# A change to a kernel

A Trainium2 kernel in raw Bass. Each change is traced through the code before it is run; then its result is given, and at the end why.

## The inputs

From the reference program:

~~~python
kernel_name = 'mk_xattn_ffn_d1_seqx_r4_a1f975'
~~~

The reference program's inputs, by name, type and shape:

~~~text
x: float32 [4, 512, 512]
ctx_1024: float32 [4, 512, 256]
L0_xattn_Wq: float32 [512, 512]
L0_xattn_bq: float32 [512]
L0_xattn_Wk: float32 [256, 512]
L0_xattn_bk: float32 [512]
L0_xattn_Wv: float32 [256, 512]
L0_xattn_bv: float32 [512]
L0_xattn_Wkv_dca: float32 [256, 1024]
L0_xattn_bkv_dca: float32 [1024]
L0_xattn_qn_w: float32 [32]
L0_xattn_qn_b: float32 [32]
L0_xattn_kn_w: float32 [32]
L0_xattn_kn_b: float32 [32]
L0_xattn_kn_dca_w: float32 [32]
L0_xattn_kn_dca_b: float32 [32]
L0_xattn_Wo: float32 [512, 512]
L0_xattn_bo: float32 [512]
L0_ffn_gate_w: float32 [64, 512]
L0_ffn_w_gate: float32 [64, 352, 512]
L0_ffn_w_up: float32 [64, 352, 512]
L0_ffn_w_down: float32 [64, 512, 352]
L0_ffn_sh_gate: float32 [704, 512]
L0_ffn_sh_up: float32 [704, 512]
L0_ffn_sh_down: float32 [512, 704]
~~~

## The kernel

This version passes the check below. Parts that the changes do not touch are left out, as marked.

~~~python
from contextlib import ExitStack
import concourse.bass as bass
from concourse import mybir
ALU = mybir.AluOpType
ACT = mybir.ActivationFunctionType
F32 = mybir.dt.float32
F32R = mybir.dt.float32r
I32 = mybir.dt.int32
AX = mybir.AxisListType.X
P = 128
NB, S, D = 4, 512, 512
DY = 256
H, HD = 16, 32
DCA = 16
MAIN = S - DCA
T = S // P
DC, YC = D // P, DY // P
E, F, FS, TOPK = 64, 352, 704, 6
N = NB * S
CAP = 2 * ((N * TOPK + E - 1) // E)
CB = CAP // P
NF = 3
FCH = [(0, 128), (128, 128), (256, 96)]
SHARED = FS // F
NO_ROW = float(1 << 20)
SC = HD ** -0.5
class Signal:
    def __init__(self, sem, per, first=0):
        self.sem, self.per, self.first = sem, per, first
    def value(self, turn, n):
        return turn * self.per + (n + self.first)
def bc(ap, shape):
    return ap.broadcast_to(shape)
def attention_phase(nc, ins, out, hbuf, table, kvd, over):
    with ExitStack() as ctx:
        def sb(name, shape, dt=F32):
            return ctx.enter_context(nc.sbuf_tensor(name, shape, dt))
        def sem(name):
            return ctx.enter_context(nc.semaphore(name))
        def sig(name, per, first=0):
            return Signal(sem(name), per, first)
        ps = ctx.enter_context(nc.psum_tensor("ps_a", [P, 8, 512], F32))
# ... lines 43 to 60 left out
        ident = sb("ident", [P, P])
# ... lines 62 to 105 left out
        def rowvec(v):
            return v.rearrange("(a n) -> a n", a=1)
        ND = NB * DCA
# ... lines 109 to 174 left out
            def centre(dve, ap, groups):
                g = ap.rearrange("p (g d) -> p g d", d=HD)
                dve.tensor_reduce(sums[:, 0:groups], g, AX, ALU.add)
                dve.drain()
                dve.tensor_scalar(sums[:, 0:groups], sums[:, 0:groups], 1.0 / HD, None, ALU.mult)
                dve.drain()
                dve.tensor_tensor(g, g, bc(sums[:, 0:groups].unsqueeze(2), [P, groups, HD]), ALU.subtract)
                dve.drain()
# ... lines 183 to 185 left out
                def cut(hi, lo, src):
                    dve.tensor_copy(hi, src)
                    dve.drain()
                    dve.tensor_tensor(lo, src, hi.bitcast(F32), ALU.subtract)
# ... lines 190 to 215 left out
            def _(act):
                act.wait_ge(consts_done, 2)
                act.wait_ge(pe_pre, 1)
                for h in range(H):
                    act.activation(ks[96:128, h, :], kt[96:128, 3, :], ACT.Copy)
                act.drain().then_inc(act_pre, 1)
            @block.tensor
            def _(pe):
                pe.wait_ge(dve_pre, 2)
                for c in range(2):
                    passes = [(a, w, y) for a, w in ((cd_hi, wd_hi), (cd_hi, wd_lo), (cd_lo, wd_hi))
                              for y in range(YC)]
                    for i, (a, w, y) in enumerate(passes):
                        last = pe.matmul(ps[0:ND, c, :], a[:, y, :], w[:, y, c * D:(c + 1) * D],
                                         start=i == 0, stop=i == len(passes) - 1)
                last.then_inc(pe_pre, 1)
# ... lines 232 to 277 left out
        passed = sem("passed")
        def give_first(eng, name):
            for s in given[name]:
                eng.sem_inc(s.sem, 1)
        HI_LO = lambda a_hi, a_lo, b_hi, b_lo: ((a_hi, b_hi), (a_hi, b_lo), (a_lo, b_hi))
        PROJ, TRB, STB, POB = 4, 6, 4, 7
# ... lines 284 to 396 left out
                    def maxima(h):
                        dve.wait_ge(score_ready.sem, score_ready.value(b, h + 1))
                        if h >= 2:
                            dve.wait_ge(nmT_ready.sem, nmT_ready.value(b, h - 1))
                        dve.tensor_reduce(nmax[:, h % 2, :, 0], ps[:, 0:T, 0:MAIN], AX, ALU.max, negate=True)
                        dve.tensor_reduce(nmax[:, h % 2, :, 1], ps[:, 0:T, MAIN:S], AX, ALU.max, negate=True)
                        dve.drain().then_inc(nmax_ready.sem, 1)
# ... lines 404 to 421 left out
                    def residual(t):
                        dve.wait_ge(att_ready.sem, att_ready.value(b, t + 1))
                        dve.tensor_tensor(x[:, t, :], ps[:, PROJ + t % 2, :], x[:, t, :], ALU.add).then_inc(x1_ready.sem, 1)
                        dve.drain()
# ... lines 426 to 496 left out
            def take(act, b, u):
                for g in (0, 2):
                    act.wait_ge(st_ready.sem, st_ready.value(b, 4 * u + g + 1))
                    dst = (qs if u < T else ks)[0:96, 4 * g:4 * g + 4, (u % T) * P:(u % T + 1) * P]
                    act.activation(dst, ps[0:96, g, :].rearrange("p (h n) -> p h n", n=P), ACT.Copy).then_inc(st_act.sem, 1)
# ... lines 502 to 563 left out
                def transpose_rows(b, ready, of, base):
                    for c in range(DC):
                        for t in range(T):
                            if c == 0:
                                ready(t)
                            last = pe.transpose(ps[:, c, t * P:(t + 1) * P], of[:, t, c * P:(c + 1) * P], ident[:])
                        last.then_inc(tr_ready.sem, 1)
                def product(dst, m, t, pairs, chunks, done):
                    steps = [(l, r, c) for l, r in pairs for c in range(chunks)]
                    for i, (l, r, c) in enumerate(steps):
                        last = pe.matmul(dst, l[:, c, t * P:t * P + m], r[:, c, :],
                                         start=i == 0, stop=i == len(steps) - 1)
                    last.then_inc(done.sem, 1)
# ... lines 577 to 619 left out
                    def scores(h):
                        for t in range(T):
                            last = pe.matmul(ps[:, t, :], qs[0:96, h, t * P:(t + 1) * P], ks[0:96, h, :], start=True, stop=True)
                        last.then_inc(score_ready.sem, 1)
                    def weigh(h, t):
                        prow = prob[:, h % 2, :, t * P:(t + 1) * P]
                        o = t * 2 * (HD + 1)
                        pe.matmul(ps[:, POB, o:o + 2 * (HD + 1)], prow[:, T - 1, :],
                                  v_last[:, h].rearrange("p c d -> p (c d)"), start=True, stop=False)
                        for c in range(T - 1):
                            last = pe.matmul(ps[:, POB, o:o + HD + 1], prow[:, c, :], v_main[:, c, h, :],
                                             start=False, stop=c == T - 2)
                        return last
# ... lines 633 to 684 left out
            def _(pool):
                pool.iota(number[:, 0:1], [[P, 1]], base=0, channel_multiplier=1,
                          allow_small_or_imprecise_dtypes=True)
                pool.iota(place[:], [[1, E]], base=0, channel_multiplier=0,
                          allow_small_or_imprecise_dtypes=True).then_inc(numbered, 1)
            @block.tensor
            def _(pe):
                pe.matmul(ps[0:E, 0, 0:1], carry[:, T, :], ones[:, 0:1], start=True, stop=True).then_inc(counted, 1)
                pe.wait_ge(marked, 1)
                pe.matmul(ps[0:E, 1, 0:1], upper[0:E, 0:E], is_over, start=True, stop=True).then_inc(ranked, 1)
                pe.wait_ge(marked, 2)
                pe.wait_ge(numbered, 1)
                pe.matmul(ps[0:1, 2, 0:E], number[0:E, 0:1], marks, start=True, stop=True)
                pe.matmul(ps[0:1, 2, E:E + 1], ones[0:E, 0:1], is_over, start=True, stop=True).then_inc(listed, 1)
# ... lines 699 to 711 left out
class Item:
    def __init__(self, pair, q, total, first):
        self.pair, self.q, self.total, self.first = pair, q, total, first
    def __add__(self, n):
        return Item(self.pair, self.q + n, self.total, self.first)
    def __sub__(self, n):
        return self + -n
    @property
    def e(self):
        return self.pair * 2 + self.q
    @property
    def parity(self):
        return self.q % 2
    @property
    def turn(self):
        return self.pair + self.q // 2
    @property
    def exists(self):
        return not isinstance(self.pair, int) or 0 <= self.e < self.total
    @property
    def shared(self):
        return self.first if not isinstance(self.pair, int) else self.e < SH_ITEMS
TOKEN_BLOCKS = N // (2 * P)
SH_ITEMS = SHARED * TOKEN_BLOCKS
ITEMS = SH_ITEMS + E
class NetworkBuffers:
    def __init__(self, nc, ctx):
        def sb(name, shape, dt=F32):
            return ctx.enter_context(nc.sbuf_tensor(name, shape, dt))
        nb = 2
        self.ps = ctx.enter_context(nc.psum_tensor("ps_c", [P, 8, 512], F32))
        self.raw_gu = sb("raw_gu", [P, 2, 2, DC * F])
        self.raw_d = sb("raw_d", [P, 2, NF, D])
        self.gu_hi, self.gu_lo = (sb(n, [P, 2, 2, DC, F], F32R) for n in ("gu_hi", "gu_lo"))
        self.d_hi, self.d_lo = (sb(n, [P, 2, NF, D], F32R) for n in ("d_hi", "d_lo"))
        self.xg = sb("xg", [P, 2, nb, D])
        self.xt_hi, self.xt_lo = (sb(n, [P, 2, DC, nb * P], F32R) for n in ("xt_hi", "xt_lo"))
        self.sg, self.h = sb("sg", [P, 2, nb * P]), sb("h", [P, 2, nb * P])
        self.h_hi, self.h_lo = (sb(n, [P, 2, NF, nb * P], F32R) for n in ("h_hi", "h_lo"))
        self.y = sb("y", [P, 2, nb, D])
        self.ids_g, self.ids_s = sb("ids_g", [P, 2, nb], I32), sb("ids_s", [P, 2, nb], I32)
        self.wsl = sb("wsl", [P, 2, nb])
        self.sg3, self.h3 = sb("sg3", [P, NF, P]), sb("h3", [P, NF, P])
        self.ids3, self.wsl3 = sb("ids3", [P, 2], I32), sb("wsl3", [P, 2])
        self.ident = sb("ident_c", [P, P])
        self.slots = sb("slots", [P, E * CB, 2])
        self.ids = sb("ids", [P, E * CB], I32)
        self.w = sb("w", [P, E * CB])
        self.sh_ids = sb("sh_ids", [P, SH_ITEMS * 2], I32)
        self.sh_w = sb("sh_w", [P, SH_ITEMS * 2])
class Pipeline:
    def __init__(self, nc, ctx):
        def sig(what, per):
            return Signal(ctx.enter_context(nc.semaphore(f"net_{what}")), per)
        def pair_of(what, per):
            return [sig(f"{what}{p}", per) for p in range(2)]
        nb = 2
        self.gu_in, self.d_in = pair_of("gu_in", 16), pair_of("d_in", 32)
        self.rows_in = pair_of("rows_in", 16 * nb)
        self.added = sig("added", 16 * nb)
        self.gu_hi, self.gu_lo = sig("gu_hi", 2), sig("gu_lo", 2)
        self.d_hi, self.d_lo = sig("d_hi", 1), sig("d_lo", 1)
        self.xt_ready = sig("xt_ready", DC)
        self.xt_hi, self.xt_lo = sig("xt_hi", DC), sig("xt_lo", DC)
        self.gu_ready = sig("gu_ready", NF)
        self.sg_ready = sig("sg_ready", NF)
        self.h_ready = sig("h_ready", NF)
        self.h_hi, self.h_lo = sig("h_hi", NF), sig("h_lo", NF)
        self.w_ready = sig("w_ready", 1)
        self.y_ready = sig("y_ready", nb)
        self.y_taken = sig("y_taken", nb)
        self.g_copied, self.s_copied = sig("g_copied", 1), sig("s_copied", 1)
        self.passed = ctx.enter_context(nc.semaphore("net_passed"))
        self.tab_in, self.ids_made, self.w_made, self.consts = (
            ctx.enter_context(nc.semaphore(f"net_{n}")) for n in ("tab_in", "ids_made", "w_made", "consts"))
LAST = ITEMS - 1
def item_blocks(nc, B, S, ins, table, hbuf, out):
    nb = 2
    W = nb * P
    ps = B.ps
    sets = 3
    XT0, GU0, Y0 = 0, 2, 5
    (gu_in, d_in, rows_in, added, gu_hi, gu_lo, d_hi, d_lo, xt_ready, xt_hi, xt_lo, gu_ready, sg_ready, h_ready,
     h_hi, h_lo, w_ready, y_ready, y_taken, g_copied, s_copied, passed) = (
# ... lines 796 to 798 left out
    def drive(eng, before, slot, after):
        shared_pairs, pairs = SH_ITEMS // 2, ITEMS // 2
        def peeled(pair):
            for q in range(2):
                slot(Item(pair, q, ITEMS, None))
        before(Item(0, 0, ITEMS, None))
        peeled(0)
        with eng.Fori(1, shared_pairs - 1) as pair:
            for q in range(2):
                slot(Item(pair, q, ITEMS, True))
        peeled(shared_pairs - 1)
        peeled(shared_pairs)
        with eng.Fori(shared_pairs + 1, pairs - 1) as pair:
            for q in range(2):
                slot(Item(pair, q, ITEMS, False))
        peeled(pairs - 1)
        after(Item(pairs - 1, 1, ITEMS, None))
    none = lambda item: None
    def gu_rows(it):
        if it.shared:
            return ins["sh_gu"][bass.ds(it.e // TOKEN_BLOCKS, 1)].rearrange("a p n -> p (a n)")
        return ins["w_gu"][bass.ds(it.e - SH_ITEMS, 1)].rearrange("a p n -> p (a n)")
    def d_rows(it):
        if it.shared:
            return ins["sh_d"][bass.ds(it.e // TOKEN_BLOCKS, 1)].rearrange("a f n -> (a f) n")
        return ins["w_d"][bass.ds(it.e - SH_ITEMS, 1)].rearrange("a f n -> (a f) n")
    def slots_of(it, shared, routed):
        return shared[:, bass.ds(it.e * nb, nb)] if it.shared else routed[:, bass.ds((it.e - SH_ITEMS) * CB, nb)]
    def gu_banks(c, m):
        bank = ps[0:m, GU0 + c % sets]
        return bank[:, 0:W], bank[:, W:2 * W]
    def chunk(item, c, back):
        n = c - back
        return item + n // NF, n % NF
    def sync_program(sp):
        def load(it):
            p = it.parity
            if (it - 2).exists:
                sp.wait_ge(gu_lo.sem, gu_lo.value((it - 2).e, 2))
            sp.dma_start(B.raw_gu[:, p].rearrange("p a n -> p (a n)"), gu_rows(it)).then_inc(gu_in[p].sem, 16)
            if (it - 2).exists:
                sp.wait_ge(d_lo.sem, d_lo.value((it - 2).e, 1))
            src = d_rows(it)
            sp.dma_start(B.raw_d[:, p, 0:2, :], src[0:2 * P, :].rearrange("(c p) n -> p c n", p=P)).then_inc(d_in[p].sem, 16)
            sp.dma_start(B.raw_d[0:FCH[2][1], p, 2, :], src[2 * P:F, :]).then_inc(d_in[p].sem, 16)
        def slot(it):
            load(it)
            if isinstance(it.pair, int) and it.e == 1:
                sp.dma_start(B.slots[:].rearrange("p n c -> p (n c)"),
                             table.rearrange("(p n) c -> p (n c)", p=P)).then_inc(S.tab_in, 16)
        drive(sp, none, slot, none)
    def gather(pool, it):
        if not it.exists:
            return
        p = it.parity
        if (it - 2).exists:
            pool.wait_ge(rows_in[p].sem, rows_in[p].value((it - 2).turn, 16 * nb))
        if isinstance(it.pair, int) and it.e == SH_ITEMS:
            pool.wait_ge(S.ids_made, 1)
        pool.tensor_copy(B.ids_g[:, p, 0:nb], slots_of(it, B.sh_ids, B.ids)).then_inc(g_copied.sem, 1)
        if (it - 2).exists:
            pool.wait_ge(xt_ready.sem, xt_ready.value((it - 2).e, DC))
        pool.wait_ge(g_copied.sem, g_copied.value(it.e, 1))
        pool.sem_inc(passed, 1)
        for k in range(nb):
            pool.indirect_dma_start(
                out=B.xg[:, p, k, :], out_offset=None, in_=hbuf,
                in_offset=bass.IndirectOffsetOnAxis(B.ids_g[:, p, k:k + 1], 0),
                bounds_check=N - 1, oob_is_err=False).then_inc(rows_in[p].sem, 16)
    def scatter(pool, it):
        if not it.exists:
# ... lines 870 to 883 left out
        def before(it):
            pool.iota(B.sh_ids[:], [[0, SHARED], [P, 2 * TOKEN_BLOCKS]], base=0, channel_multiplier=1)
            pool.memset(B.xg[:], 0.0)
            pool.memset(B.sh_w[:], 1.0)
            pool.memset(B.ident[:], 0.0)
            pool.drain()
            pool.affine_select(out=B.ident[:], in_=B.ident[:], compare_op=ALU.not_equal, fill=1.0,
                               base=0, pattern=[[-1, P]], channel_multiplier=1)
            pool.drain().then_inc(S.consts, 2)
            gather(pool, it)
            gather(pool, it + 1)
        def slot(it):
            gather(pool, it + 2)
            scatter(pool, it - 1)
        def after(it):
            tail()
            scatter(pool, it)
            pool.wait_ge(added.sem, added.value(it.e, 16 * nb))
# ... lines 902 to 931 left out
        src = ps[:, XT0 + c % 2, 0:W]
# ... lines 933 to 940 left out
    def scalar_program(act, tail):
        def before(it):
            cut_gu(act, it, 0, True)
            cut_gu(act, it, 1, True)
            for c in range(DC):
                cut_x(act, it, c, True)
        def silu(it, c):
            m = FCH[c][1]
            act.wait_ge(gu_ready.sem, gu_ready.value(it.e, c + 1))
            j, n = chunk(it, c, 2)
            if j.exists:
                act.wait_ge(h_ready.sem, h_ready.value(j.e, n + 1))
            act.activation(B.sg[0:m, (it.parity * NF + c) % 2, 0:W], gu_banks(c, m)[0], ACT.Silu).then_inc(sg_ready.sem, 1)
        def high(it, c):
            m = FCH[c][1]
            act.wait_ge(h_ready.sem, h_ready.value(it.e, c + 1))
            if c == 0 and (it - 2).exists:
                act.wait_ge(y_ready.sem, y_ready.value((it - 2).e, nb))
            act.activation(B.h_hi[0:m, it.parity, c, 0:W], B.h[0:m, (it.parity * NF + c) % 2, 0:W], ACT.Copy).then_inc(h_hi.sem, 1)
# ... lines 960 to 974 left out
        def results(it):
            if not it.exists:
                return
            act.wait_ge(w_ready.sem, w_ready.value(it.e, 1))
            if (it - 2).exists:
                act.wait_ge(added.sem, added.value((it - 2).e, 16 * nb))
            for k in range(nb):
                act.wait_ge(y_ready.sem, y_ready.value(it.e, k + 1))
                act.activation(B.y[:, it.parity, k, :], ps[:, Y0 + k % 2, :], ACT.Copy,
                                          scale=B.wsl[:, it.parity, k:k + 1]).then_inc(y_taken.sem, 1)
        def after(it):
            tail()
            results(it)
        drive(act, before, slot, after)
    def vector_program(dve):
        def before(it):
            cut_gu(dve, it, 0, False)
            cut_gu(dve, it, 1, False)
            for c in range(DC):
                cut_x(dve, it, c, False)
            dve.wait_ge(S.tab_in, 16)
            dve.tensor_copy(B.ids[:], B.slots[:, :, 0]).then_inc(S.ids_made, 1)
            dve.tensor_copy(B.w[:], B.slots[:, :, 1]).then_inc(S.w_made, 1)
            dve.wait_ge(S.consts, 2)
        def mix(it, c):
            m = FCH[c][1]
            dve.wait_ge(sg_ready.sem, sg_ready.value(it.e, c + 1))
            j, n = chunk(it, c, 2)
            if j.exists:
                dve.wait_ge(h_hi.sem, h_hi.value(j.e, n + 1))
            b = (it.parity * NF + c) % 2
            dve.tensor_tensor(B.h[0:m, b, 0:W], B.sg[0:m, b, 0:W], gu_banks(c, m)[1], ALU.mult).then_inc(h_ready.sem, 1)
        def rest(it, c):
            m = FCH[c][1]
            dve.wait_ge(h_hi.sem, h_hi.value(it.e, c + 1))
            dve.tensor_tensor(B.h_lo[0:m, it.parity, c, 0:W], B.h[0:m, (it.parity * NF + c) % 2, 0:W],
                                      B.h_hi[0:m, it.parity, c, 0:W].bitcast(F32), ALU.subtract).then_inc(h_lo.sem, 1)
        def slot(it):
            if (it - 2).exists:
                dve.wait_ge(y_taken.sem, y_taken.value((it - 2).e, nb))
            if isinstance(it.pair, int) and it.e == SH_ITEMS:
                dve.wait_ge(S.w_made, 1)
# ... lines 1017 to 1031 left out
    def tensor_program(pe, tail):
        def transpose_chunk(it, c):
            if not it.exists:
                return
            if c == 0:
                pe.wait_ge(rows_in[it.parity].sem, rows_in[it.parity].value(it.turn, 16 * nb))
            j, n = (it, c - 2) if c >= 2 else (it - 1, c + 2)
            if j.exists:
                pe.wait_ge(xt_lo.sem, xt_lo.value(j.e, n + 1))
            for k in range(nb):
                last = pe.transpose(ps[:, XT0 + c % 2, k * P:(k + 1) * P],
                                    B.xg[:, it.parity, k, c * P:(c + 1) * P], B.ident[:])
            last.then_inc(xt_ready.sem, 1)
        def gate_up(it, c):
            o, m = FCH[c]
            p = it.parity
            if c == 0:
                pe.wait_ge(gu_lo.sem, gu_lo.value(it.e, 2))
                pe.wait_ge(xt_lo.sem, xt_lo.value(it.e, DC))
            j, n = chunk(it, c, sets)
            if j.exists:
                pe.wait_ge(h_ready.sem, h_ready.value(j.e, n + 1))
            for half in range(2):
                steps = [(w, x, d) for w, x in ((B.gu_hi, B.xt_hi), (B.gu_hi, B.xt_lo), (B.gu_lo, B.xt_hi))
                         for d in range(DC)]
                for i, (w, x, d) in enumerate(steps):
                    last = pe.matmul(gu_banks(c, m)[half], w[:, p, half, d, o:o + m], x[:, p, d, 0:W],
                                     start=i == 0, stop=i == len(steps) - 1)
            last.then_inc(gu_ready.sem, 1)
        def down(it):
            if not it.exists:
                return
            p = it.parity
            pe.wait_ge(d_lo.sem, d_lo.value(it.e, 1))
            pe.wait_ge(h_lo.sem, h_lo.value(it.e, NF))
            for k in range(nb):
                if (it - 1).exists:
                    pe.wait_ge(y_taken.sem, y_taken.value((it - 1).e, k + 1))
                steps = [(h, w, c) for h, w in ((B.h_hi, B.d_hi), (B.h_hi, B.d_lo), (B.h_lo, B.d_hi))
                         for c in range(NF)]
                for i, (h, w, c) in enumerate(steps):
                    m = FCH[c][1]
                    last = pe.matmul(ps[:, Y0 + k % 2, :], h[0:m, p, c, k * P:(k + 1) * P], w[0:m, p, c, :],
                                     start=i == 0, stop=i == len(steps) - 1)
                last.then_inc(y_ready.sem, 1)
        def before(it):
            pe.wait_ge(S.consts, 2)
            for c in range(DC):
                transpose_chunk(it, c)
        def slot(it):
            gate_up(it, 0)
            transpose_chunk(it + 1, 0)
            transpose_chunk(it + 1, 1)
            gate_up(it, 1)
            transpose_chunk(it + 1, 2)
            transpose_chunk(it + 1, 3)
            gate_up(it, 2)
            down(it - 1)
        def after(it):
            tail()
            down(it)
        drive(pe, before, slot, after)
    return dict(sync=sync_program, gpsimd=pool_program, scalar=scalar_program,
                vector=vector_program, tensor=tensor_program)
def third_blocks(nc, ctx, B, S, over, ins, hbuf, out):
    nb = 2
    ps = B.ps
    XT0, GU0, Y0 = 0, 2, 5
    def sig(what, per, first=0):
        return Signal(ctx.enter_context(nc.semaphore(f"third_{what}")), per, first)
    gu_in, d_in = sig("gu_in", 16), sig("d_in", 32)
    rows_in = sig("rows_in", 16)
    added = sig("added", 16)
    ids_copied, w_copied = sig("ids_copied", 1), sig("w_copied", 1)
    xt_ready, xt_hi, xt_lo = sig("xt_ready", 1), sig("xt_hi", 1), sig("xt_lo", 1)
    gu_hi, gu_lo = sig("gu_hi", 2), sig("gu_lo", 2)
    d_hi, d_lo = sig("d_hi", 1), sig("d_lo", 1)
    gu_ready, sg_ready = sig("gu_ready", NF), sig("sg_ready", NF)
    h_ready, h_hi, h_lo = sig("h_ready", NF), sig("h_hi", NF), sig("h_lo", NF)
    y_ready, y_taken = sig("y_ready", 1), sig("y_taken", 1)
    passed = ctx.enter_context(nc.semaphore("third_passed"))
    def xt_bank(p):
        return ps[:, XT0 + p, :].rearrange("p (c n) -> p c n", c=DC)
    def xt(p):
        return B.xt_hi[:, p, :, 0:P], B.xt_lo[:, p, :, 0:P]
    def gate(c):
        return ps[0:FCH[c][1], GU0 + c, 0:P]
    def up(c):
        return ps[0:FCH[c][1], GU0 + c, P:2 * P]
    def half_h(p, c):
        m = FCH[c][1]
        return B.h_hi[0:m, p, c, 0:P], B.h_lo[0:m, p, c, 0:P]
    def each(eng, body):
        LONG = N * TOPK // (2 * P + 1)
        many = eng.value_load(over[0:1, E:E + 1], min_val=0, max_val=E)
        with eng.Fori(0, (LONG + 1) // 2) as pair:
            for q in range(2):
                j = pair * 2 + q
                with eng.If(many > j):
                    body(j, q)
    def expert(eng, j):
        return eng.value_load(over[0:1, bass.ds(j, 1)], min_val=0, max_val=E - 1)
    def sync(sp):
        def load(e, p):
            src = ins["w_d"][bass.ds(e, 1)].rearrange("a f n -> (a f) n")
            sp.dma_start(B.raw_gu[:, p].rearrange("p a n -> p (a n)"),
                         ins["w_gu"][bass.ds(e, 1)].rearrange("a p n -> p (a n)")).then_inc(gu_in.sem, 16)
            sp.dma_start(B.raw_d[:, p, 0:2, :], src[0:2 * P, :].rearrange("(c p) n -> p c n", p=P)).then_inc(d_in.sem, 16)
            sp.dma_start(B.raw_d[0:FCH[2][1], p, 2, :], src[2 * P:F, :]).then_inc(d_in.sem, 16)
        sp.wait_ge(S.gu_lo.sem, S.gu_lo.value(LAST, 2))
        sp.wait_ge(S.d_lo.sem, S.d_lo.value(LAST, 1))
        load(expert(sp, 0), 0)
        def body(j, p):
            e = expert(sp, j + 1)
            sp.wait_ge(gu_lo.sem, gu_lo.value(j, 2))
            sp.wait_ge(d_lo.sem, d_lo.value(j, 1))
            load(e, 1 - p)
        each(sp, body)
    def gather(pool, j, p):
        e = expert(pool, j)
        pool.tensor_copy(B.wsl3[:, p:p + 1], B.w[:, bass.ds(e * CB + 2, 1)]).then_inc(w_copied.sem, 1)
        pool.tensor_copy(B.ids3[:, p:p + 1], B.ids[:, bass.ds(e * CB + 2, 1)]).then_inc(ids_copied.sem, 1)
        pool.wait_ge(ids_copied.sem, ids_copied.value(j, 1))
        pool.sem_inc(passed, 1)
        pool.indirect_dma_start(
            out=B.xg[:, p, 0, :], out_offset=None, in_=hbuf,
            in_offset=bass.IndirectOffsetOnAxis(B.ids3[:, p:p + 1], 0),
            bounds_check=N - 1, oob_is_err=False).then_inc(rows_in.sem, 16)
    def gpsimd_first(pool):
        pool.wait_ge(S.xt_ready.sem, S.xt_ready.value(LAST, DC))
        gather(pool, 0, 0)
    def gpsimd(pool):
        def body(j, p):
            pool.wait_ge(xt_ready.sem, xt_ready.value(j, 1))
            gather(pool, j + 1, 1 - p)
            pool.wait_ge(y_taken.sem, y_taken.value(j, 1))
            pool.sem_inc(passed, 1)
            pool.indirect_dma_start(
                out=out, out_offset=bass.IndirectOffsetOnAxis(B.ids3[:, p:p + 1], 0),
                in_=B.y[:, p, 0, :], in_offset=None, bounds_check=N - 1, oob_is_err=False,
                compute_op=ALU.add).then_inc(added.sem, 16)
            pool.wait_ge(added.sem, added.value(j, 16))
            pool.sem_inc(passed, 1)
        each(pool, body)
    def act_gu(act, j, p, half):
        act.activation(B.gu_hi[:, p, half], B.raw_gu[:, p, half].rearrange("p (c f) -> p c f", c=DC),
                       ACT.Copy).then_inc(gu_hi.sem, 1)
    def act_d(act, j, p):
        act.wait_ge(d_in.sem, d_in.value(j, 32))
        act.activation(B.d_hi[0:P, p, 0:2], B.raw_d[0:P, p, 0:2], ACT.Copy)
        act.activation(B.d_hi[0:96, p, 2], B.raw_d[0:96, p, 2], ACT.Copy).then_inc(d_hi.sem, 1)
    def act_x(act, j, p):
        act.wait_ge(xt_ready.sem, xt_ready.value(j, 1))
        act.activation(xt(p)[0], xt_bank(p), ACT.Copy).then_inc(xt_hi.sem, 1)
    def scalar_first(act):
        act.wait_ge(gu_in.sem, gu_in.value(0, 16))
        act.wait_ge(S.gu_ready.sem, S.gu_ready.value(LAST - 1, NF))
        act_gu(act, 0, 0, 0)
        act_gu(act, 0, 0, 1)
        act_x(act, 0, 0)
        act.wait_ge(S.y_ready.sem, S.y_ready.value(LAST - 1, nb))
        act_d(act, 0, 0)
    def scalar(act):
        act.wait_ge(S.y_ready.sem, S.y_ready.value(LAST, nb))
        act.wait_ge(S.added.sem, S.added.value(LAST, 16 * nb))
        def silu(j, c):
            act.wait_ge(gu_ready.sem, gu_ready.value(j, c + 1))
            act.activation(B.sg3[0:FCH[c][1], c, :], gate(c), ACT.Silu).then_inc(sg_ready.sem, 1)
        def high(j, p, c):
            act.wait_ge(h_ready.sem, h_ready.value(j, c + 1))
            act.activation(half_h(p, c)[0], B.h3[0:FCH[c][1], c, :], ACT.Copy).then_inc(h_hi.sem, 1)
        def body(j, p):
            act.wait_ge(gu_in.sem, gu_in.value(j + 1, 16))
            act_gu(act, j + 1, 1 - p, 0)
            silu(j, 0)
            high(j, p, 0)
            act_gu(act, j + 1, 1 - p, 1)
            act_x(act, j + 1, 1 - p)
            silu(j, 1)
            high(j, p, 1)
            act_d(act, j + 1, 1 - p)
            silu(j, 2)
            high(j, p, 2)
            act.wait_ge(y_ready.sem, y_ready.value(j, 1))
            act.wait_ge(w_copied.sem, w_copied.value(j, 1))
            act.activation(B.y[:, p, 0, :], ps[:, Y0 + p, :], ACT.Copy, scale=B.wsl3[:, p:p + 1]).then_inc(y_taken.sem, 1)
        each(act, body)
    def dve_gu(dve, j, p, half):
        dve.wait_ge(gu_hi.sem, gu_hi.value(j, half + 1))
        dve.tensor_tensor(B.gu_lo[:, p, half], B.raw_gu[:, p, half].rearrange("p (c f) -> p c f", c=DC),
                          B.gu_hi[:, p, half].bitcast(F32), ALU.subtract).then_inc(gu_lo.sem, 1)
    def dve_x(dve, j, p):
        dve.wait_ge(xt_hi.sem, xt_hi.value(j, 1))
        dve.tensor_tensor(xt(p)[1], xt_bank(p), xt(p)[0].bitcast(F32), ALU.subtract).then_inc(xt_lo.sem, 1)
    def dve_d(dve, j, p):
        dve.wait_ge(d_hi.sem, d_hi.value(j, 1))
        dve.tensor_tensor(B.d_lo[:, p, 0:2], B.raw_d[:, p, 0:2], B.d_hi[:, p, 0:2].bitcast(F32), ALU.subtract)
        dve.tensor_tensor(B.d_lo[0:96, p, 2], B.raw_d[0:96, p, 2], B.d_hi[0:96, p, 2].bitcast(F32),
                          ALU.subtract).then_inc(d_lo.sem, 1)
    def vector(dve):
        dve_gu(dve, 0, 0, 0)
        dve_gu(dve, 0, 0, 1)
        dve_x(dve, 0, 0)
        dve_d(dve, 0, 0)
        def mix(j, c):
            m = FCH[c][1]
            dve.wait_ge(sg_ready.sem, sg_ready.value(j, c + 1))
            dve.tensor_tensor(B.h3[0:m, c, :], B.sg3[0:m, c, :], up(c), ALU.mult).then_inc(h_ready.sem, 1)
        def rest(j, p, c):
            dve.wait_ge(h_hi.sem, h_hi.value(j, c + 1))
            hh, hl = half_h(p, c)
            dve.tensor_tensor(hl, B.h3[0:FCH[c][1], c, :], hh.bitcast(F32), ALU.subtract).then_inc(h_lo.sem, 1)
        def body(j, p):
            dve_gu(dve, j + 1, 1 - p, 0)
            mix(j, 0)
            rest(j, p, 0)
            dve_gu(dve, j + 1, 1 - p, 1)
            dve_x(dve, j + 1, 1 - p)
            mix(j, 1)
            rest(j, p, 1)
            dve_d(dve, j + 1, 1 - p)
            mix(j, 2)
            rest(j, p, 2)
        each(dve, body)
    def rows_turned(pe, j, p):
        pe.wait_ge(rows_in.sem, rows_in.value(j, 16))
        for c in range(DC):
            last = pe.transpose(ps[:, XT0 + p, c * P:(c + 1) * P], B.xg[:, p, 0, c * P:(c + 1) * P], B.ident[:])
        last.then_inc(xt_ready.sem, 1)
    def tensor_first(pe):
        pe.wait_ge(S.xt_lo.sem, S.xt_lo.value(LAST, DC))
        rows_turned(pe, 0, 0)
    def tensor(pe):
        pe.wait_ge(S.h_ready.sem, S.h_ready.value(LAST, NF))
        pe.wait_ge(S.y_taken.sem, S.y_taken.value(LAST, nb))
        def gate_up(j, p, c):
            o, m = FCH[c]
            for half, dst in enumerate((gate(c), up(c))):
                steps = [(w, x, d) for w, x in ((B.gu_hi, xt(p)[0]), (B.gu_hi, xt(p)[1]), (B.gu_lo, xt(p)[0]))
                         for d in range(DC)]
                for i, (w, x, d) in enumerate(steps):
                    last = pe.matmul(dst, w[:, p, half, d, o:o + m], x[:, d, :],
                                     start=i == 0, stop=i == len(steps) - 1)
            last.then_inc(gu_ready.sem, 1)
        def body(j, p):
            pe.wait_ge(gu_lo.sem, gu_lo.value(j, 2))
            pe.wait_ge(xt_lo.sem, xt_lo.value(j, 1))
            gate_up(j, p, 0)
            rows_turned(pe, j + 1, 1 - p)
            gate_up(j, p, 1)
            gate_up(j, p, 2)
            pe.wait_ge(d_lo.sem, d_lo.value(j, 1))
            pe.wait_ge(h_lo.sem, h_lo.value(j, NF))
            steps = [(w, a, c) for w, a in ((B.d_hi, 0), (B.d_lo, 0), (B.d_hi, 1)) for c in range(NF)]
            for i, (w, a, c) in enumerate(steps):
                last = pe.matmul(ps[:, Y0 + p, :], half_h(p, c)[a], w[0:FCH[c][1], p, c, :],
                                 start=i == 0, stop=i == len(steps) - 1)
            last.then_inc(y_ready.sem, 1)
        each(pe, body)
    return dict(sync=sync, gpsimd_first=gpsimd_first, gpsimd=gpsimd, scalar_first=scalar_first, scalar=scalar,
                vector=vector, tensor_first=tensor_first, tensor=tensor)
def network_phase(nc, ins, out, hbuf, table, over):
    with ExitStack() as ctx:
        B = NetworkBuffers(nc, ctx)
        S = Pipeline(nc, ctx)
# ... lines 1297 to 1301 left out
            def _(sp):
                items["sync"](sp)
                thirds["sync"](sp)
            @block.gpsimd
            def _(pool):
                items["gpsimd"](pool, lambda: thirds["gpsimd_first"](pool))
                thirds["gpsimd"](pool)
            @block.scalar
            def _(act):
                items["scalar"](act, lambda: thirds["scalar_first"](act))
                thirds["scalar"](act)
            @block.vector
            def _(dve):
                items["vector"](dve)
                thirds["vector"](dve)
            @block.tensor
            def _(pe):
                items["tensor"](pe, lambda: thirds["tensor_first"](pe))
                thirds["tensor"](pe)
def program(nc, ins, out):
    with ExitStack() as ctx:
        over = ctx.enter_context(nc.sbuf_tensor("over", [P, E + 1], I32))
        hbuf = nc.dram_tensor("h2_rows", [N, D], F32, kind="Internal").ap()
        table = nc.dram_tensor("slot_table", [E * CAP, 2], F32, kind="Internal").ap()
        kvd = nc.dram_tensor("kv_dca", [NB * DCA, 2 * D], F32, kind="Internal").ap()
        attention_phase(nc, ins, out, hbuf, table, kvd, over)
        network_phase(nc, ins, out, hbuf, table, over)
def kernel(x, ctx_1024, L0_xattn_Wq, L0_xattn_bq, L0_xattn_Wk, L0_xattn_bk, L0_xattn_Wv, L0_xattn_bv,
# ... lines 1330 to 1338 left out
    ctx_t = np.asarray(ctx_1024).transpose(0, 2, 1)
    def gate_up(gate, up):
        w = np.stack([gate, up], 1).reshape(-1, 2, F, DC, P)
        return c(w.transpose(0, 4, 1, 3, 2).reshape(-1, P, 2 * DC * F))
# ... lines 1343 to 1349 left out
        w_gu=gate_up(np.asarray(L0_ffn_w_gate), np.asarray(L0_ffn_w_up)),
# ... lines 1351 to 1354 left out
    ins = {k: nc.dram_tensor(f"in_{k}", a.shape, mybir.dt.from_np(a.dtype), kind="ExternalInput").ap()
           for k, a in arrays.items()}
    out = nc.dram_tensor("out_0", (NB, S, D), F32, kind="ExternalOutput").ap()
# ... lines 1358 to 1361 left out
~~~

## The check

Each version is built for the chip and then run in the instruction-level simulator with its race detector on. The run must end, and the outputs must be finite and agree with the reference within bounds. A version can fail by a data race, a semaphore race, a deadlock, NaN or inf, wrong values, a read of memory that it has not written, or a refusal by the build. The simulator fills memory that was never written with NaN and refuses most reads of bytes that still belong to an earlier tile.

## Change 1, to the kernel above

~~~diff
--- before.py
+++ after.py
@@ -752,7 +752,8 @@
         self.ids_g, self.ids_s = sb("ids_g", [P, 2, nb], I32), sb("ids_s", [P, 2, nb], I32)
         self.wsl = sb("wsl", [P, 2, nb])
         self.sg3, self.h3 = sb("sg3", [P, NF, P]), sb("h3", [P, NF, P])
-        self.ids3, self.wsl3 = sb("ids3", [P, 2], I32), sb("wsl3", [P, 2])
+        self.ids3, self.ids3s = sb("ids3", [P, 2], I32), sb("ids3s", [P, 2], I32)
+        self.wsl3 = sb("wsl3", [P, 2])
         self.ident = sb("ident_c", [P, P])
         self.slots = sb("slots", [P, E * CB, 2])
         self.ids = sb("ids", [P, E * CB], I32)
@@ -1093,15 +1094,32 @@
         drive(pe, before, slot, after)
     return dict(sync=sync_program, gpsimd=pool_program, scalar=scalar_program,
                 vector=vector_program, tensor=tensor_program)
+class Third:
+    def __init__(self, pair, q):
+        self.pair, self.q = pair, q
+    def __add__(self, n):
+        return Third(self.pair, self.q + n)
+    @property
+    def p(self):
+        return self.q % 2
+    @property
+    def turn(self):
+        return self.pair + self.q // 2
+    @property
+    def j(self):
+        return self.pair * 2 + self.q
+FIRST = Third(0, 0)
 def third_blocks(nc, ctx, B, S, over, ins, hbuf, out):
     nb = 2
     ps = B.ps
     XT0, GU0, Y0 = 0, 2, 5
     def sig(what, per, first=0):
         return Signal(ctx.enter_context(nc.semaphore(f"third_{what}")), per, first)
-    gu_in, d_in = sig("gu_in", 16), sig("d_in", 32)
+    gu_in, d_in = ([sig(f"{what}{p}", per) for p in range(2)] for what, per in (("gu_in", 16), ("d_in", 32)))
     rows_in = sig("rows_in", 16)
     added = sig("added", 16)
+    y_free = sig("y_free", 1, first=1)
+    s_copied = sig("s_copied", 1)
     ids_copied, w_copied = sig("ids_copied", 1), sig("w_copied", 1)
     xt_ready, xt_hi, xt_lo = sig("xt_ready", 1), sig("xt_hi", 1), sig("xt_lo", 1)
     gu_hi, gu_lo = sig("gu_hi", 2), sig("gu_lo", 2)
@@ -1123,168 +1141,186 @@
         return B.h_hi[0:m, p, c, 0:P], B.h_lo[0:m, p, c, 0:P]
     def each(eng, body):
         LONG = N * TOPK // (2 * P + 1)
+        GROUP = 8
         many = eng.value_load(over[0:1, E:E + 1], min_val=0, max_val=E)
-        with eng.Fori(0, (LONG + 1) // 2) as pair:
-            for q in range(2):
-                j = pair * 2 + q
-                with eng.If(many > j):
-                    body(j, q)
-    def expert(eng, j):
-        return eng.value_load(over[0:1, bass.ds(j, 1)], min_val=0, max_val=E - 1)
+        with eng.Fori(0, (LONG + GROUP - 1) // GROUP) as group:
+            with eng.If(many > group * GROUP):
+                with eng.Fori(0, GROUP // 2) as pair:
+                    for q in range(2):
+                        j = group * GROUP + pair * 2 + q
+                        with eng.If(many > j):
+                            body(Third(group * (GROUP // 2) + pair, q))
+        return many
+    def expert(eng, b):
+        return eng.value_load(over[0:1, bass.ds(b.j, 1)], min_val=0, max_val=E - 1)
     def sync(sp):
-        def load(e, p):
+        def load(e, b):
             src = ins["w_d"][bass.ds(e, 1)].rearrange("a f n -> (a f) n")
-            sp.dma_start(B.raw_gu[:, p].rearrange("p a n -> p (a n)"),
-                         ins["w_gu"][bass.ds(e, 1)].rearrange("a p n -> p (a n)")).then_inc(gu_in.sem, 16)
-            sp.dma_start(B.raw_d[:, p, 0:2, :], src[0:2 * P, :].rearrange("(c p) n -> p c n", p=P)).then_inc(d_in.sem, 16)
-            sp.dma_start(B.raw_d[0:FCH[2][1], p, 2, :], src[2 * P:F, :]).then_inc(d_in.sem, 16)
+            sp.dma_start(B.raw_gu[:, b.p].rearrange("p a n -> p (a n)"),
+                         ins["w_gu"][bass.ds(e, 1)].rearrange("a p n -> p (a n)")).then_inc(gu_in[b.p].sem, 16)
+            sp.dma_start(B.raw_d[:, b.p, 0:2, :], src[0:2 * P, :].rearrange("(c p) n -> p c n", p=P)).then_inc(d_in[b.p].sem, 16)
+            sp.dma_start(B.raw_d[0:FCH[2][1], b.p, 2, :], src[2 * P:F, :]).then_inc(d_in[b.p].sem, 16)
         sp.wait_ge(S.gu_lo.sem, S.gu_lo.value(LAST, 2))
         sp.wait_ge(S.d_lo.sem, S.d_lo.value(LAST, 1))
-        load(expert(sp, 0), 0)
-        def body(j, p):
-            e = expert(sp, j + 1)
-            sp.wait_ge(gu_lo.sem, gu_lo.value(j, 2))
-            sp.wait_ge(d_lo.sem, d_lo.value(j, 1))
-            load(e, 1 - p)
+        load(expert(sp, FIRST), FIRST)
+        load(expert(sp, FIRST + 1), FIRST + 1)
+        def body(b):
+            e = expert(sp, b + 2)
+            sp.wait_ge(d_lo.sem, d_lo.value(b.j, 1))
+            load(e, b + 2)
         each(sp, body)
-    def gather(pool, j, p):
-        e = expert(pool, j)
-        pool.tensor_copy(B.wsl3[:, p:p + 1], B.w[:, bass.ds(e * CB + 2, 1)]).then_inc(w_copied.sem, 1)
-        pool.tensor_copy(B.ids3[:, p:p + 1], B.ids[:, bass.ds(e * CB + 2, 1)]).then_inc(ids_copied.sem, 1)
-        pool.wait_ge(ids_copied.sem, ids_copied.value(j, 1))
+    def gather(pool, b):
+        e = expert(pool, b)
+        pool.tensor_copy(B.wsl3[:, b.p:b.p + 1], B.w[:, bass.ds(e * CB + 2, 1)]).then_inc(w_copied.sem, 1)
+        pool.tensor_copy(B.ids3[:, b.p:b.p + 1], B.ids[:, bass.ds(e * CB + 2, 1)]).then_inc(ids_copied.sem, 1)
+        pool.wait_ge(ids_copied.sem, ids_copied.value(b.j, 1))
         pool.sem_inc(passed, 1)
         pool.indirect_dma_start(
-            out=B.xg[:, p, 0, :], out_offset=None, in_=hbuf,
-            in_offset=bass.IndirectOffsetOnAxis(B.ids3[:, p:p + 1], 0),
+            out=B.xg[:, b.p, 0, :], out_offset=None, in_=hbuf,
+            in_offset=bass.IndirectOffsetOnAxis(B.ids3[:, b.p:b.p + 1], 0),
             bounds_check=N - 1, oob_is_err=False).then_inc(rows_in.sem, 16)
     def gpsimd_first(pool):
         pool.wait_ge(S.xt_ready.sem, S.xt_ready.value(LAST, DC))
-        gather(pool, 0, 0)
+        pool.sem_inc(y_free.sem, 2)
+        gather(pool, FIRST)
     def gpsimd(pool):
-        def body(j, p):
-            pool.wait_ge(xt_ready.sem, xt_ready.value(j, 1))
-            gather(pool, j + 1, 1 - p)
-            pool.wait_ge(y_taken.sem, y_taken.value(j, 1))
+        def body(b):
+            pool.wait_ge(xt_ready.sem, xt_ready.value(b.j, 1))
+            gather(pool, b + 1)
+            e = expert(pool, b)
+            if b.q:
+                pool.wait_ge(added.sem, added.value(b.j - 1, 16))
+                pool.sem_inc(y_free.sem, 1)
+            else:
+                with pool.If(b.j > 0):
+                    pool.wait_ge(added.sem, added.value(b.j, 0))
+                    pool.sem_inc(y_free.sem, 1)
+            pool.tensor_copy(B.ids3s[:, b.p:b.p + 1], B.ids[:, bass.ds(e * CB + 2, 1)]).then_inc(s_copied.sem, 1)
+            pool.wait_ge(s_copied.sem, s_copied.value(b.j, 1))
+            pool.wait_ge(y_taken.sem, y_taken.value(b.j, 1))
             pool.sem_inc(passed, 1)
             pool.indirect_dma_start(
-                out=out, out_offset=bass.IndirectOffsetOnAxis(B.ids3[:, p:p + 1], 0),
-                in_=B.y[:, p, 0, :], in_offset=None, bounds_check=N - 1, oob_is_err=False,
+                out=out, out_offset=bass.IndirectOffsetOnAxis(B.ids3s[:, b.p:b.p + 1], 0),
+                in_=B.y[:, b.p, 0, :], in_offset=None, bounds_check=N - 1, oob_is_err=False,
                 compute_op=ALU.add).then_inc(added.sem, 16)
-            pool.wait_ge(added.sem, added.value(j, 16))
-            pool.sem_inc(passed, 1)
-        each(pool, body)
-    def act_gu(act, j, p, half):
-        act.activation(B.gu_hi[:, p, half], B.raw_gu[:, p, half].rearrange("p (c f) -> p c f", c=DC),
+        many = each(pool, body)
+        with pool.If(many > 0):
+            pool.wait_ge(added.sem, added.value(many, 0))
+    def act_gu(act, b, half):
+        act.activation(B.gu_hi[:, b.p, half], B.raw_gu[:, b.p, half].rearrange("p (c f) -> p c f", c=DC),
                        ACT.Copy).then_inc(gu_hi.sem, 1)
-    def act_d(act, j, p):
-        act.wait_ge(d_in.sem, d_in.value(j, 32))
-        act.activation(B.d_hi[0:P, p, 0:2], B.raw_d[0:P, p, 0:2], ACT.Copy)
-        act.activation(B.d_hi[0:96, p, 2], B.raw_d[0:96, p, 2], ACT.Copy).then_inc(d_hi.sem, 1)
-    def act_x(act, j, p):
-        act.wait_ge(xt_ready.sem, xt_ready.value(j, 1))
-        act.activation(xt(p)[0], xt_bank(p), ACT.Copy).then_inc(xt_hi.sem, 1)
+    def act_d(act, b):
+        act.wait_ge(d_in[b.p].sem, d_in[b.p].value(b.turn, 32))
+        act.activation(B.d_hi[0:P, b.p, 0:2], B.raw_d[0:P, b.p, 0:2], ACT.Copy)
+        act.activation(B.d_hi[0:96, b.p, 2], B.raw_d[0:96, b.p, 2], ACT.Copy).then_inc(d_hi.sem, 1)
+    def act_x(act, b):
+        act.wait_ge(xt_ready.sem, xt_ready.value(b.j, 1))
+        act.activation(xt(b.p)[0], xt_bank(b.p), ACT.Copy).then_inc(xt_hi.sem, 1)
     def scalar_first(act):
-        act.wait_ge(gu_in.sem, gu_in.value(0, 16))
+        act.wait_ge(gu_in[0].sem, gu_in[0].value(0, 16))
         act.wait_ge(S.gu_ready.sem, S.gu_ready.value(LAST - 1, NF))
-        act_gu(act, 0, 0, 0)
-        act_gu(act, 0, 0, 1)
-        act_x(act, 0, 0)
+        act_gu(act, FIRST, 0)
+        act_gu(act, FIRST, 1)
+        act_x(act, FIRST)
         act.wait_ge(S.y_ready.sem, S.y_ready.value(LAST - 1, nb))
-        act_d(act, 0, 0)
+        act_d(act, FIRST)
     def scalar(act):
         act.wait_ge(S.y_ready.sem, S.y_ready.value(LAST, nb))
         act.wait_ge(S.added.sem, S.added.value(LAST, 16 * nb))
-        def silu(j, c):
-            act.wait_ge(gu_ready.sem, gu_ready.value(j, c + 1))
+        def silu(b, c):
+            act.wait_ge(gu_ready.sem, gu_ready.value(b.j, c + 1))
             act.activation(B.sg3[0:FCH[c][1], c, :], gate(c), ACT.Silu).then_inc(sg_ready.sem, 1)
-        def high(j, p, c):
-            act.wait_ge(h_ready.sem, h_ready.value(j, c + 1))
-            act.activation(half_h(p, c)[0], B.h3[0:FCH[c][1], c, :], ACT.Copy).then_inc(h_hi.sem, 1)
-        def body(j, p):
-            act.wait_ge(gu_in.sem, gu_in.value(j + 1, 16))
-            act_gu(act, j + 1, 1 - p, 0)
-            silu(j, 0)
-            high(j, p, 0)
-            act_gu(act, j + 1, 1 - p, 1)
-            act_x(act, j + 1, 1 - p)
-            silu(j, 1)
-            high(j, p, 1)
-            act_d(act, j + 1, 1 - p)
-            silu(j, 2)
-            high(j, p, 2)
-            act.wait_ge(y_ready.sem, y_ready.value(j, 1))
-            act.wait_ge(w_copied.sem, w_copied.value(j, 1))
-            act.activation(B.y[:, p, 0, :], ps[:, Y0 + p, :], ACT.Copy, scale=B.wsl3[:, p:p + 1]).then_inc(y_taken.sem, 1)
+        def high(b, c):
+            act.wait_ge(h_ready.sem, h_ready.value(b.j, c + 1))
+            act.activation(half_h(b.p, c)[0], B.h3[0:FCH[c][1], c, :], ACT.Copy).then_inc(h_hi.sem, 1)
+        def body(b):
+            n = b + 1
+            act.wait_ge(gu_in[n.p].sem, gu_in[n.p].value(n.turn, 16))
+            act_gu(act, n, 0)
+            silu(b, 0)
+            high(b, 0)
+            act_gu(act, n, 1)
+            silu(b, 1)
+            high(b, 1)
+            silu(b, 2)
+            high(b, 2)
+            act_x(act, n)
+            act_d(act, n)
+            act.wait_ge(y_ready.sem, y_ready.value(b.j, 1))
+            act.wait_ge(w_copied.sem, w_copied.value(b.j, 1))
+            act.wait_ge(y_free.sem, y_free.value(b.j, 0))
+            act.activation(B.y[:, b.p, 0, :], ps[:, Y0 + b.p, :], ACT.Copy, scale=B.wsl3[:, b.p:b.p + 1]).then_inc(y_taken.sem, 1)
         each(act, body)
-    def dve_gu(dve, j, p, half):
-        dve.wait_ge(gu_hi.sem, gu_hi.value(j, half + 1))
-        dve.tensor_tensor(B.gu_lo[:, p, half], B.raw_gu[:, p, half].rearrange("p (c f) -> p c f", c=DC),
-                          B.gu_hi[:, p, half].bitcast(F32), ALU.subtract).then_inc(gu_lo.sem, 1)
-    def dve_x(dve, j, p):
-        dve.wait_ge(xt_hi.sem, xt_hi.value(j, 1))
-        dve.tensor_tensor(xt(p)[1], xt_bank(p), xt(p)[0].bitcast(F32), ALU.subtract).then_inc(xt_lo.sem, 1)
-    def dve_d(dve, j, p):
-        dve.wait_ge(d_hi.sem, d_hi.value(j, 1))
-        dve.tensor_tensor(B.d_lo[:, p, 0:2], B.raw_d[:, p, 0:2], B.d_hi[:, p, 0:2].bitcast(F32), ALU.subtract)
-        dve.tensor_tensor(B.d_lo[0:96, p, 2], B.raw_d[0:96, p, 2], B.d_hi[0:96, p, 2].bitcast(F32),
+    def dve_gu(dve, b, half):
+        dve.wait_ge(gu_hi.sem, gu_hi.value(b.j, half + 1))
+        dve.tensor_tensor(B.gu_lo[:, b.p, half], B.raw_gu[:, b.p, half].rearrange("p (c f) -> p c f", c=DC),
+                          B.gu_hi[:, b.p, half].bitcast(F32), ALU.subtract).then_inc(gu_lo.sem, 1)
+    def dve_x(dve, b):
+        dve.wait_ge(xt_hi.sem, xt_hi.value(b.j, 1))
+        dve.tensor_tensor(xt(b.p)[1], xt_bank(b.p), xt(b.p)[0].bitcast(F32), ALU.subtract).then_inc(xt_lo.sem, 1)
+    def dve_d(dve, b):
+        dve.wait_ge(d_hi.sem, d_hi.value(b.j, 1))
+        dve.tensor_tensor(B.d_lo[:, b.p, 0:2], B.raw_d[:, b.p, 0:2], B.d_hi[:, b.p, 0:2].bitcast(F32), ALU.subtract)
+        dve.tensor_tensor(B.d_lo[0:96, b.p, 2], B.raw_d[0:96, b.p, 2], B.d_hi[0:96, b.p, 2].bitcast(F32),
                           ALU.subtract).then_inc(d_lo.sem, 1)
     def vector(dve):
-        dve_gu(dve, 0, 0, 0)
-        dve_gu(dve, 0, 0, 1)
-        dve_x(dve, 0, 0)
-        dve_d(dve, 0, 0)
-        def mix(j, c):
+        dve_gu(dve, FIRST, 0)
+        dve_gu(dve, FIRST, 1)
+        dve_x(dve, FIRST)
+        dve_d(dve, FIRST)
+        def mix(b, c):
             m = FCH[c][1]
-            dve.wait_ge(sg_ready.sem, sg_ready.value(j, c + 1))
+            dve.wait_ge(sg_ready.sem, sg_ready.value(b.j, c + 1))
             dve.tensor_tensor(B.h3[0:m, c, :], B.sg3[0:m, c, :], up(c), ALU.mult).then_inc(h_ready.sem, 1)
-        def rest(j, p, c):
-            dve.wait_ge(h_hi.sem, h_hi.value(j, c + 1))
-            hh, hl = half_h(p, c)
+        def rest(b, c):
+            dve.wait_ge(h_hi.sem, h_hi.value(b.j, c + 1))
+            hh, hl = half_h(b.p, c)
             dve.tensor_tensor(hl, B.h3[0:FCH[c][1], c, :], hh.bitcast(F32), ALU.subtract).then_inc(h_lo.sem, 1)
-        def body(j, p):
-            dve_gu(dve, j + 1, 1 - p, 0)
-            mix(j, 0)
-            rest(j, p, 0)
-            dve_gu(dve, j + 1, 1 - p, 1)
-            dve_x(dve, j + 1, 1 - p)
-            mix(j, 1)
-            rest(j, p, 1)
-            dve_d(dve, j + 1, 1 - p)
-            mix(j, 2)
-            rest(j, p, 2)
+        def body(b):
+            n = b + 1
+            dve_gu(dve, n, 0)
+            mix(b, 0)
+            rest(b, 0)
+            dve_gu(dve, n, 1)
+            mix(b, 1)
+            rest(b, 1)
+            mix(b, 2)
+            rest(b, 2)
+            dve_x(dve, n)
+            dve_d(dve, n)
         each(dve, body)
-    def rows_turned(pe, j, p):
-        pe.wait_ge(rows_in.sem, rows_in.value(j, 16))
+    def rows_turned(pe, b):
+        pe.wait_ge(rows_in.sem, rows_in.value(b.j, 16))
         for c in range(DC):
-            last = pe.transpose(ps[:, XT0 + p, c * P:(c + 1) * P], B.xg[:, p, 0, c * P:(c + 1) * P], B.ident[:])
+            last = pe.transpose(ps[:, XT0 + b.p, c * P:(c + 1) * P], B.xg[:, b.p, 0, c * P:(c + 1) * P], B.ident[:])
         last.then_inc(xt_ready.sem, 1)
     def tensor_first(pe):
         pe.wait_ge(S.xt_lo.sem, S.xt_lo.value(LAST, DC))
-        rows_turned(pe, 0, 0)
+        rows_turned(pe, FIRST)
     def tensor(pe):
         pe.wait_ge(S.h_ready.sem, S.h_ready.value(LAST, NF))
         pe.wait_ge(S.y_taken.sem, S.y_taken.value(LAST, nb))
-        def gate_up(j, p, c):
+        def gate_up(b, c):
             o, m = FCH[c]
             for half, dst in enumerate((gate(c), up(c))):
-                steps = [(w, x, d) for w, x in ((B.gu_hi, xt(p)[0]), (B.gu_hi, xt(p)[1]), (B.gu_lo, xt(p)[0]))
+                steps = [(w, x, d) for w, x in ((B.gu_hi, xt(b.p)[0]), (B.gu_hi, xt(b.p)[1]), (B.gu_lo, xt(b.p)[0]))
                          for d in range(DC)]
                 for i, (w, x, d) in enumerate(steps):
-                    last = pe.matmul(dst, w[:, p, half, d, o:o + m], x[:, d, :],
+                    last = pe.matmul(dst, w[:, b.p, half, d, o:o + m], x[:, d, :],
                                      start=i == 0, stop=i == len(steps) - 1)
             last.then_inc(gu_ready.sem, 1)
-        def body(j, p):
-            pe.wait_ge(gu_lo.sem, gu_lo.value(j, 2))
-            pe.wait_ge(xt_lo.sem, xt_lo.value(j, 1))
-            gate_up(j, p, 0)
-            rows_turned(pe, j + 1, 1 - p)
-            gate_up(j, p, 1)
-            gate_up(j, p, 2)
-            pe.wait_ge(d_lo.sem, d_lo.value(j, 1))
-            pe.wait_ge(h_lo.sem, h_lo.value(j, NF))
+        def body(b):
+            pe.wait_ge(gu_lo.sem, gu_lo.value(b.j, 2))
+            pe.wait_ge(xt_lo.sem, xt_lo.value(b.j, 1))
+            gate_up(b, 0)
+            gate_up(b, 1)
+            gate_up(b, 2)
+            rows_turned(pe, b + 1)
+            pe.wait_ge(d_lo.sem, d_lo.value(b.j, 1))
+            pe.wait_ge(h_lo.sem, h_lo.value(b.j, NF))
             steps = [(w, a, c) for w, a in ((B.d_hi, 0), (B.d_lo, 0), (B.d_hi, 1)) for c in range(NF)]
             for i, (w, a, c) in enumerate(steps):
-                last = pe.matmul(ps[:, Y0 + p, :], half_h(p, c)[a], w[0:FCH[c][1], p, c, :],
+                last = pe.matmul(ps[:, Y0 + b.p, :], half_h(b.p, c)[a], w[0:FCH[c][1], b.p, c, :],
                                  start=i == 0, stop=i == len(steps) - 1)
             last.then_inc(y_ready.sem, 1)
         each(pe, body)
~~~

### Trace

1. Hunks in order.
- NetworkBuffers: new SBUF tile `ids3s` [P, 2] I32, 8 bytes a partition; `wsl3` moves to its own line.
- New class `Third`: `p`, `turn`, `j` from `pair`, `q`.
- Signals: `gu_in`, `d_in` become one per parity; new `y_free` (first=1) and `s_copied`.
- `each`: groups of 8, two nested Fori, returns `many`.
- `sync`: two loads ahead, and the `gu_lo` wait is gone.
- `gpsimd`: scatter ids recopied to `ids3s`; the wait on `added` comes one block later; `y_free` increments; final wait.
- `scalar`, `vector`: `act_x`, `act_d`, `dve_x`, `dve_d` move to the end of the body; a `y_free` wait before `B.y`.
- `tensor`: `rows_turned` moves behind `gate_up(b, 2)`.

2. Loop trips. LONG = 2048*6 // 257 = 47. Groups = (47+7)//8 = 6, so j runs 0..47, guarded by `many > j`. `Third(group*4 + pair, q)` gives j = group*8 + pair*2 + q, the same j as in the If. For b+2 with q=1, q becomes 3: p=1, turn=pair+1, j+2. All consistent. Largest index read is 47+2 = 49 in `over`, which has 65 columns.

3. Is `over[many+1]` a valid expert? The earlier version read up to `over[many]`. `pe.matmul(ps[0:1, 2, 0:E], number[0:E, 0:1], marks...)` produces all 64 columns. Columns past the last rank would hold a zero sum, but the copy and `marks` are left out. The previous read at `many` already needed such an entry, and index 1 when many is 0 is of the same kind. No printed line makes it invalid.

4. Loads. `load(expert(sp, FIRST), FIRST)` fills parity 0, FIRST+1 parity 1, after `S.gu_lo` and `S.d_lo` of LAST = 79. Those cover items 78 and 79, the last users of both raw halves, so the early parity 1 load is ordered.
In the body, `sp.wait_ge(d_lo.sem, d_lo.value(b.j, 1))` alone precedes the overwrite of `raw_gu[b.p]`. Could a `dve_gu(b)` still read it? On DVE both `dve_gu(n, ...)` precede `dve_d(n)`, which carries the increment. The Trainium skill says VectorE is strict FIFO, and that the next op starts after the pipe empties, held cases aside; the reads of `raw_gu` are therefore behind. `dve_gu` itself waited for `gu_hi`, so ACT's reads are behind too. The first, unincremented op of `dve_d` depends on the same order.

5. Input semaphores. Block 0 uses `gu_in[0]` ≥ 16, block 1 `gu_in[1]` ≥ 16, block 2 `gu_in[0]` ≥ 32. The load of block 2 is issued only after `d_lo` = 1, hence after ACT passed `gu_in[0]` ≥ 16 and `d_in[0]` ≥ 32. The skill warns that two DMAs in flight on one semaphore can fill each other's count; here `d_in` has two, but the wait asks for the full 32 of both, and the next pair is not yet issued. Splitting by parity is what makes the two-deep load sound.

6. `y_free`. Pool adds 2 in `gpsimd_first`. ACT block j waits for j+1: 1 and 2 are met at once. Pool body 1 (q=1) waits `added` ≥ 16, increments to 3; ACT block 2 needs 3, and overwrites y[0], which scatter 0 read. Body 2 waits `added.value(2, 0)` = 32, increments to 4; ACT block 3 needs 4, scatter 1 done. Generally body j raises it to j+2 after scatter j-1, and block j+1 needs j+2. All increments come from Pool in order, so no other increment can meet the wait. Body 0 skips by `pool.If(b.j > 0)`. For blocks 0 and 1 the item scatters are covered by ACT's `S.added` wait.

7. `added` and `out`. Scatter j is issued after `added` ≥ 16j. At most one accumulate is in flight, so neither lost additions nor mixed counts arise. After the loop `added.value(many, 0)` = 16*many catches the last scatter.

8. Ids and weights. `ids3s[b.p]` is written by Pool's `tensor_copy` in body j, waited through `s_copied` ≥ j+1 before the scatter reads it. Its former reader, scatter j-2, is covered by `added` ≥ 16j. `ids3[1-p]` is rewritten in body j; its reader was gather j-1, finished since `xt_ready` of j was awaited. `wsl3[1-p]` is rewritten by gather j+1; its reader, ACT's scale in block j-1, is behind `y_taken` of j-1, awaited in Pool body j-1. I32 to I32 copies on Pool in SBUF are legal.

9. PSUM. `rows_turned(b+1)` writes bank 0 or 1, whose last readers were ACT and DVE for block b-1; PE waited `xt_lo` of b at the start. `gate_up(b+1, 0)` writes bank 2; the readers of block b are behind `h_lo.value(b.j, NF)`, awaited before `down`. Bank 5+p is rewritten by block b after `gu_lo` of b; that follows `gu_hi` of b, done in ACT body b-1, behind the y read of block b-2 in ACT order. No unguarded bank overlap appears.

10. Operand tiles. `act_gu(n, 0)` overwrites `gu_hi[1-p]` used by `gate_up(b-1)`; ACT body b-1 ended after `y_ready` of b-1. `xt_hi[n.p]` is written after `xt_ready` of n, later in PE order than those matmuls. `d_hi` and `d_lo` of n.p were read by down(b-1), also behind `y_ready`. For b=0, `scalar` waits `S.y_ready` LAST.

11. Deadlock with moved steps? PE: gates of b, then rows of b+1. Pool body b needs only `xt_ready` of b to gather b+1. ACT finishes the three silu/high steps before `act_x(n)`, DVE its three mix/rest before `dve_x(n)`; PE's `down` needs `h_lo` of b, which none of the moved steps delays. ACT then needs `y_ready(b)`, `w_copied(b)`, `y_free` j+1 from Pool body j-1. Pool body j-1 waits `added` and `y_taken` of earlier blocks. No cycle. For b=M-1, all n=M work exists: sp has loaded M, Pool gathers M.

12. Tail. With M blocks sp loads through M+1; nobody waits for the load of M+1. Does anything conflict? After the thirds no printed instruction touches `raw_gu` or `raw_d`, and its semaphores are not waited again. With M=0, FIRST+1 is such a load. How block exit treats an outstanding input DMA is in the left-out lines of `network_phase` or the builder; the Trainium skill does not say.

13. Weighing. No certain fault was found. The riskiest new access is the overwrite of `raw_gu[b.p]` with only `d_lo` awaited, closed by `dve_d` standing behind both `dve_gu` calls on one in-order engine. The un-awaited last load is the remaining doubt. The expected outcome is a pass.

Verdict before the run: it passes the check (chance of passing: 77 in 100).

### Result

The version failed with a semaphore race.

~~~text
SemaphoreRace: The program ends on core 0 but no engine of the core is ordered after these semaphore increments. Wait for each on core 0 before the program ends (a plain Pool drain also waits for Pool's own DMAs):
  semaphore $195 third_gu_in1: SP (I-3284) (incremented it to 48)
  semaphore $197 third_d_in1: SP (I-3289) (incremented it to 80), SP (I-3294) (incremented it to 96)
~~~

## Trying a fix

Step 12 found it: nobody waits for the load of M+1. Increments to 48 on `third_gu_in1` and to 80 and 96 on `third_d_in1` are block 5's, so M is 4. Odd M moves it to parity 0. SP must await both parities' totals after `each`, keeping the two-deep load.

~~~diff
--- before.py
+++ after.py
@@ -1169,5 +1169,8 @@
             sp.wait_ge(d_lo.sem, d_lo.value(b.j, 1))
             load(e, b + 2)
-        each(sp, body)
+        many = each(sp, body)
+        for p in range(2):
+            sp.wait_ge(gu_in[p].sem, gu_in[p].value((many + (1 - p)) // 2, 16))
+            sp.wait_ge(d_in[p].sem, d_in[p].value((many + (1 - p)) // 2, 32))
     def gather(pool, b):
         e = expert(pool, b)
~~~

For M = 4 both parities hold three loads, so the waits ask for 48 and 96, exactly the totals issued. M = 0 gives 16 and 32. Every load is issued before these waits, so they cannot deadlock. The remaining risk is the division of a loaded register value inside a wait; the kernel divides loop expressions in its row slices and already waits on `many`. A hidden wrong value is possible but less likely. Chance of passing: 88 in 100.

The patched version passed the check.

The pass confirms that awaiting both parities' totals on SP cures the fault at M = 4; the patched version was not run on a chip, and M = 0 and odd M went untested. The waits on block M repeat ACT's. The change keeps its two-deep load, and gives up only SP's early end. The load of M+1 remains; skipping it should also do, but was not tried.

## Why change 1 failed

The deciding rule comes from the message: before the program ends, some engine must be ordered after every load's semaphore increments. The passing kernel loaded only 0 to M, and `act.wait_ge(gu_in.sem, gu_in.value(j + 1, 16))` with `act_d(act, j + 1, 1 - p)` met them all. The message reports increments that nothing is ordered after, not a wrong value.

The trace in hindsight. Step 12 stood on the fault: "nobody waits for the load of M+1". It then asked only whether later instructions touch `raw_gu` or `raw_d`, and deferred the rest to unseen block-exit handling. Step 13 kept it as a doubt beneath a forecast of a pass.

The printed code pointed the other way. The passing kernel's last load, index M, is cut into high and low parts but reaches no matmul, and ACT still awaits it. Change 1 itself adds `pool.wait_ge(added.sem, added.value(many, 0))` behind the loop for the last scatter. Setting the last index loaded against the last one awaited would have left one load to be explained.

A smaller slip: step 2 gives 49 as the largest index into `over`. That is the loop's bound. If `many` is at most LONG = 47, the last body is j = 46 and reads index 48; either fits 65 columns. Step 4 also turns the held rule round: the Trainium skill's VectorE page has a held instruction start only when every earlier one has finished, and one that is not held start earlier. Its conclusion about `raw_gu` was not what failed, since the patched version keeps that order and passed. Steps 5 and 6, on the input counts and on `y_free`, hold on recount.

To carry over. When a change deepens a DMA prefetch, compare the last index loaded with the last index awaited. A surplus load fails this check, even if nothing reads its data, when no engine is ordered after its semaphore increments before the program ends.
